# A change to a kernel

A Trainium2 kernel in raw Bass. Each change is traced through the code before it is run; then its result is given, and at the end why.

## The inputs

From the reference program:

~~~python
kernel_name = 'mk_decoder_postln_d2_seqx_r8_729a65'
~~~

The reference program's inputs, by name, type and shape:

~~~text
x: float32 [4, 256, 256]
itok_BxS_13_99985: int32 [4, 256]
ctx_2048: float32 [4, 256, 256]
itok_BxS_0_1023: int32 [4, 256]
L0_attn_Wq: float32 [256, 256]
L0_attn_Wk: float32 [256, 256]
L0_attn_Wv: float32 [256, 256]
L0_attn_Wo: float32 [256, 256]
L0_ffn_U: float32 [8, 256, 64]
L0_ffn_V: float32 [8, 64, 256]
L0_ffn_W1: float32 [256, 256]
L0_ffn_b1: float32 [256]
L0_ffn_W2: float32 [256, 8]
L0_ffn_b2: float32 [8]
L1_attn_proj_in_w: float32 [256, 256]
L1_attn_proj_in_b: float32 [256]
L1_attn_proj_out_w: float32 [256, 256]
L1_attn_proj_out_b: float32 [256]
L1_attn_A: float32 [256, 16]
L1_attn_B_w: float32 [16, 256]
L1_attn_C_w: float32 [256, 16]
L1_attn_D_param: float32 [256]
L1_xattn_W_kvc: float32 [256, 64]
L1_xattn_W_dq: float32 [256, 96]
L1_xattn_W_uq: float32 [96, 2048]
L1_xattn_W_qr: float32 [96, 1024]
L1_xattn_W_uk: float32 [64, 2048]
L1_xattn_W_kr: float32 [64, 64]
L1_xattn_W_uv: float32 [64, 2048]
L1_xattn_W_o: float32 [2048, 256]
L1_ffn_gate_w: float32 [16, 256]
L1_ffn_w_gate: float32 [16, 176, 256]
L1_ffn_w_up: float32 [16, 176, 256]
L1_ffn_w_down: float32 [16, 256, 176]
~~~

## The kernel

This version passes the check below. Parts that the changes do not touch are left out, as marked.

~~~python
def build(nc, d, out):
    import numpy as np
    from concourse import mybir
    from contextlib import ExitStack
    f32, f32r, bf16 = mybir.dt.float32, mybir.dt.float32r, mybir.dt.bfloat16
    i32, u16 = mybir.dt.int32, mybir.dt.uint16
    ALU = mybir.AluOpType
    ACT = mybir.ActivationFunctionType
    AX = mybir.AxisListType.X
    B, S, D = 4, 256, 256
    P = 128
    T = B * S
    NT = T // P
    DC = D // P
    HALF = 512
    NH = 16
    NPAIR = NH // 2
    PAD = 32
    HD0 = 16
    EPS = 1e-5
    QC, KVC = 96, 64
    MLA_SCALE = float((128 + 64) ** -0.5)
    ST = 16
# ... lines 24 to 32 left out
    RING = {"a4_": 5}
# ... lines 34 to 39 left out
    with ctx:
# ... lines 41 to 43 left out
        def sem(name):
            if name not in sems:
                sems[name] = ctx.enter_context(nc.semaphore(name))
            return sems[name]
        x_tok = sb("x_tok", [P, NT, D])
        xT = sb("xT", [P, DC, T])
        with nc.sbuf_tensor("A", [P, 16384], f32) as A:
# ... lines 51 to 53 left out
        C = sb("C", [P, 8192])
# ... lines 55 to 57 left out
        ident = sb("ident", [P, P])
# ... lines 59 to 69 left out
        vecs = sb("vecs", [P, 8, 2])
        rows = sb("rows", [1, 8 + 256 + 128])
        small = sb("small", [P, 12, 128])
# ... lines 73 to 76 left out
        w2s = sb("w2s", [P, DC, 8])
        pieces = sb("pieces", [P, NT, 48])
# ... lines 79 to 85 left out
        bank = [psum[:, i, :] for i in range(8)]
        def view(t, at, shape, dt=None):
            n = 1
            for k in shape[1:]:
                n *= k
            v = t[0:shape[0], at:at + n]
            if len(shape) == 3:
                v = v.rearrange("p (a b) -> p a b", a=shape[1])
            if len(shape) == 4:
                v = v.rearrange("p (a b c) -> p a b c", a=shape[1], b=shape[2])
            return v
# ... lines 97 to 101 left out
        distance = [ctx_flat[:, 1664:1920], view(C, 4096, [P, 256])]
        qk_tok = view(A, 0, [P, NT, 2 * NH * PAD])
        qT = view(A, 8192, [P, 4, T])
        kT = view(A, 12288, [P, 4, T])
        oT = qT
        o_tok = view(A, 0, [P, NT, D])
        oN = view(A, 12288, [P, DC, T])
        wqk = view(C, 0, [P, DC, 2 * D])
        wv = view(C, 1024, [P, DC, D])
        wo = view(C, 3072, [P, DC, D])
        v_sum = view(C, 5376, [P, NT, NH * VW]).rearrange("p i (h w) -> p i h w", w=VW)
# ... lines 113 to 117 left out
        w1 = view(C, 5376, [P, DC, D])
        vT = view(C, 5888, [P, DC, 512])
        uw = view(C, 6912, [P, 4, D])
        causal = sb("causal", [P, P])
        causal_b = sb("causal_b", [P, P], bf16)
        w_uqT = view(A, 8192, [P, NH, QC])
        w_ukT = view(A, 9728, [P, NH, KVC])
        w_uvT = view(A, 10752, [P, NH, KVC])
        w_o = view(A, 11776, [P, NH, D])
        row_copy = view(C, 0, [P, 2, 512])
        tid_f = view(C, 3584, [P, T])
        emask = [view(C, 1024 + 512 * e, [P, 512]).bitcast(bf16) for e in range(E0)]
        tid_i = tid_f.bitcast(i32)
        lt_tmp = view(C, 4608, [P, 512]).bitcast(bf16)
        free_T = probsT[:, :, :, :, :].rearrange("p a b c d -> p (a b c d)")
        free_P = probs[:, :, :, :].rearrange("p a b c -> p (a b c)")
        pinT = view(free_T, 0, [P, DC, D])
        poutT = view(free_T, 512, [P, DC, D])
        Cw2 = view(free_T, 1024, [P, DC, P])
        hid_parts0 = view(A_rounded, 0, [P, 8, 2, HALF])
        hid0 = view(free_T, 0, [P, 4, HALF])
# ... lines 139 to 144 stand in the diff
        x_p = view(A, 2048, [P, NT, D])
        hs = view(A, 4096, [P, 2 * DC * 4, 2 * S]).rearrange("p (h c j) t -> p h c j t", h=2, c=DC)
        scaled = view(A, 12288, [P, 4, 1024]).rearrange("p r (i d) -> p r i d", i=4)
        zT = [view(free_P, 0, [P, HALF]), view(C, 3584, [P, HALF])]
        half_bias = view(free_P, 1024, [P, D])
        zsel = view(C, 2560, [P, 4, 32])
        qm = view(A, 8192, [P, 2 * NH, S])
        om = view(A, 0, [P, NPAIR, T])
        keys_a = view(C, 0, [P, T])
        keys_b = view(C, 1024, [P, T])
        kv_tok = view(C, 2048, [P, NT, KVC])
        wqr_raw = view(C, 3584, [QC, NPAIR, P])
        wqr_swp = view(C, 4608, [QC, NPAIR, P])
        w_dq = view(C, 5632, [P, DC, QC])
        w_kvc = view(C, 5824, [P, DC, P])
        w_kr = view(C, 6080, [KVC, 2, P])
        tab_kc = view(C, 6336, [P, S])
        tab_ks = view(C, 6592, [P, S])
        iota4 = view(C, 6848, [P, 256])
        ropes = view(C, 7104, [P, 2, 512])
# ... lines 165 to 167 left out
        qc_parts = view(parts, 6144, [QC, 2, T])
        x0_parts = view(parts, 6144, [P, 2, DC, T])
# ... lines 170 to 176 left out
        x_parts = view(parts, 0, [P, 2, DC, T])
        gu_parts = view(parts, 4096, [P, 2, 2, GU])
        down_parts = view(parts, 6144, [P, 3, 2, DN])
        hid_parts = view(parts, 7680, [P, HID, 2, HALF])
        cw_rows = view(A, 8192, [P, T])
        silu1 = view(A, 9216, [P, 2, HALF])
        hid1 = view(A, 10240, [P, 2, HALF])
        raw = [view(C, (GU + DN) * r, [P, GU + DN]) for r in range(RAW)]
        def bc(ap, n, dim=1):
            v = ap.unsqueeze(dim)
            shape = list(v.shape)
            shape[dim] = n
            return v.broadcast_to(shape)
        LOADS = {
            "ld_first": ("wqk",), "ld_wv": ("wv",), "ld_rope": ("rope",), "ld_square": ("ident", "causal"),
            "ld_const": ("x_tok", "tid"), "ld_decay": ("decay",),
            "ld_out": ("wo",), "ld_fold": ("w_uqT", "w_ukT", "w_uvT", "w_o"), "ld_ctx": ("ctxT",),
# ... lines 194 to 199 stand in the diff
        def loaded(eng, *names):
            for g in sorted({GROUP[n] for n in names}):
                eng.wait_ge(sem(g), 16 * len(LOADS[g]))
        def scan_unit(n):
            return n // 4 % 4, n // 16, n % 4
        SCAN_UNITS = 2 * ST
        def scale_tokens(eng, n, tiles, scale_op, done):
# ... lines 207 to 212 left out
            for i in tiles:
                at = ST * (4 * half + i) + 4 * q + j
                last = scale_op(scaled[:, n % 4, i, :], x_p[:, 4 * half + i, :], small[:, 3, at:at + 1])
# ... lines 216 to 258 left out
        def _(sp):
            def load(name, dst, src=None):
                sp.dma_start(dst, d[name] if src is None else src).then_inc(sem(GROUP[name]), 16)
# ... lines 262 to 264 left out
            load("wqk", wqk)
            load("wv", wv)
            load("rope", rope[:, :, :, :])
            load_x(1, slice(2 * P, 4 * P))
            load("ident", ident[:, :])
            load("causal", causal[:, :])
            load_x(2, slice(4 * P, T))
            load("decay", decay[:, :, :])
            load("x_tok", x_tok[:, :, :])
            load("tid", tid_i, d["tid"].partition_broadcast(P))
            load("wo", wo)
            load("ctxT", ctxT[:, :, :, :])
            load("w2s", w2s[:, :, :])
            load("vecs", vecs[:, :, :])
            load("rows", rows[:, :])
            load("wBT", wBT[:, :, :])
            load("seg", seg_i[:, :])
            load("wgateT", wgateT[:, :, :])
            load("sel_e", sel_e[:, :].bitcast(u16))
            sp.wait_ge(sem("fin"), NT)
            load("w1", w1)
            load("vT", vT)
            load("uw", uw)
            load("w_uqT", w_uqT)
            load("w_ukT", w_ukT)
# ... lines 290 to 295 stand in the diff
            load("half_bias", half_bias, d["half_bias"].partition_broadcast(P))
            sp.wait_ge(sem("fin"), 3 * NT)
            load("wqr_raw", wqr_raw)
            load("wqr_swp", wqr_swp)
            load("w_dq", w_dq)
            load("w_kvc", w_kvc)
            load("w_kr", w_kr)
            load("tab_kc", tab_kc)
            load("tab_ks", tab_ks)
            load("iota4", iota4)
            sp.wait_ge(sem("k_tok"), 1)
            load("tab_qc", tab_qc)
            load("tab_qs", tab_qs)
            load("reset", reset)
# ... lines 310 to 319 left out
        def _(pe):
            mm = pe.matmul
            def product3(o, left, right, first, last):
                for n, (l, r) in enumerate(((0, 0), (1, 0), (0, 1))):
                    ins = mm(o, left[l], right[r], start=first and n == 0, stop=last and n == 2,
                             skip_group_check=True)
# ... lines 326 to 380 left out
            def turn(i):
# ... lines 382 to 384 left out
                for w in range(2):
                    for c in range(4):
                        at = NH * PAD * w + c * P
# ... lines 388 to 409 left out
            def row_scores(o, qt):
# ... lines 411 to 418 left out
                for g in range(4):
                    diagonal = psum[:, g, 0:2 * keys].rearrange("p (c k) -> p c k", c=2)[:, :, qt * P:keys]
                    last = mm(diagonal, ident_b[:, :], bc(causal_b[:, :], 2), start=False, stop=True,
                              skip_group_check=True)
# ... lines 423 to 441 left out
            def apply0(o):
                b, c0 = oct_at(o)
                pe.wait_ge(sem("a0_cut"), 2 * (o + 1))
                for cc in range(2):
                    for kt in range(2):
                        probs_of = expT0[o % 2] if kt == 0 else expT1[o % 2]
                        queries = (2 - kt) * P
                        for g in range(4):
                            at = (2 * g + cc) * queries
# ... lines 451 to 530 left out
            def up(k):
# ... lines 532 to 536 left out
                for r in range(2):
                    for c in range(DC):
                        mm(o, ctx_parts[:, r, DC * e + c, fc * P:(fc + 1) * P], x_parts[:, 0, c, hh],
                           start=(r == 0 and c == 0), stop=False)
                pe.wait_ge(sem("r_xlo"), 2 * (half + 1))
                for c in range(DC):
                    last = mm(o, ctx_parts[:, 0, DC * e + c, fc * P:(fc + 1) * P], x_parts[:, 1, c, hh],
# ... lines 544 to 561 left out
            loaded(pe, "w1", "w2s", "vT", "uw", "rows")
            def hidden(half):
                for c in range(DC):
# ... lines 565 to 567 left out
                    proj(bank[6 * half + c][:, :], w1, c * P, half).then_inc(sem("f_h"), 1)
            def low_rank(k):
                if k < 2:
                    pe.wait_ge(sem("r_mul"), 15 + k)
                elif k < 4:
                    pe.wait_ge(sem("f_hT"), k - 1)
                if k >= 4:
                    pe.wait_ge(sem("f_vx"), k - 3)
# ... lines 576 to 591 stand in the diff
                    pe.wait_ge(sem("fold_out"), f - 1)
                for p in range(4 * f, 4 * f + 4) if f < 2 else range(2 * f - 4, 2 * f - 2):
                    for j in range(2):
                        h = 2 * p + j
                        if f < 2:
                            at = (p % 4) * P + (1 - j) * KVC
                            last = mm(o[0:QC, at:at + KVC], w_uqT[:, h, :], w_ukT[:, h, :],
                                      start=True, stop=True)
                        else:
                            last = mm(o[KVC * j:KVC * j + KVC, (p % 2) * D:(p % 2 + 1) * D],
                                      w_uvT[:, h, :], w_o[:, h, :], start=True, stop=True)
# ... lines 603 to 614 stand in the diff
            logits(0)
            final(1, range(4, NT), out1)
            low_rank(2)
# ... lines 618 to 628 stand in the diff
                    low_rank(k + 3)
            def out2(i, o):
                pe.wait_ge(sem("f_vx"), 4 * (i // 4 + 1))
                pe.wait_ge(sem("f_bc_s"), 8)
                for c in range(4):
                    last = mm(o, vxa[:, c, i * P:(i + 1) * P], uw[:, c, :], start=(c == 0), stop=(c == 3))
                return last
            close(2, out2)
            loaded(pe, "pinT", "wBT", "Cw2", "poutT")
# ... lines 638 to 641 left out
            def step_sizes(half):
                pe.wait_ge(sem("s_xpT"), 2 * (half + 1))
                o = bank[(2, 7)[half]]
                for i in range(4):
                    at = (4 * half + i) * P
                    for c in range(DC):
                        last = mm(o[:, ST * i:ST * (i + 1)], xpT[:, c, at:at + P], wBT[:, c, :],
                                  start=(c == 0), stop=(c == DC - 1))
                last.then_inc(sem("s_pre"), 1)
            def tokens_back(half):
                for w in range(2):
                    o = bank[((3, 0), (4, 5))[half][w]]
                    for i in range(2):
                        at = (4 * half + 2 * w + i) * P
                        for c in range(DC):
                            last = pe.transpose(o[:, (2 * i + c) * P:(2 * i + c + 1) * P],
                                                xpT[:, c, at:at + P], ident[:, :])
# ... lines 659 to 678 left out
            def outputs(half):
                pe.wait_ge(sem("s_zT"), half + 1)
                for c in range(DC):
                    o = bank[(4, 2)[half] + c]
                    mm(o[:, :], Cw2[:, c, :], zT[half], start=True, stop=True).then_inc(sem("s_y"), 1)
# ... lines 684 to 801 left out
            def scores4(u, o):
# ... lines 803 to 807 left out
                for j in range(2):
                    last = mm(o3[:, j, :], qm[:, query_slot(NPAIR * b + p) + j, qt * P:(qt + 1) * P],
                              (keys_a, keys_b)[j][:, b * S:(b + 1) * S], start=True, stop=True,
                              skip_group_check=True)
                return last
            def apply4(g, o):
                b = g // 8
                for kc in range(2):
                    for j in range(2):
                        last = mm(o[KVC * j:KVC * j + KVC, 0:S], kv_tok[:, 2 * b + kc, :],
                                  probsT[:, g % 2, kc, j, :], start=(kc == 0), stop=(kc == 1),
                                  skip_group_check=True)
# ... lines 820 to 832 left out
            def gate_up(k):
# ... lines 834 to 839 left out
                for w, name in enumerate(("m_g", "m_u")):
                    if k == 1 and w == 1:
                        pe.wait_ge(sem("m_sub"), 1)
                    for dc in range(DC):
                        at = (DC * w + dc) * P
# ... lines 845 to 889 left out
        def _(dve):
            tt, ts, stt, cp = dve.tensor_tensor, dve.tensor_scalar, dve.scalar_tensor_tensor, dve.tensor_copy
            chain = [0]
            def link(ins):
                chain[0] += 1
                ins.then_inc(sem("dve_chain"), 1)
                dve.wait_ge(sem("dve_chain"), chain[0])
            def residual(k, i, scale, place):
                dve.wait_ge(sem("fin"), NT * k + i + 1)
                if i == 0:
                    if k == 0:
                        loaded(dve, "x_tok")
                    else:
                        dve.wait_ge(sem("ln_t"), 4 * k)
                stt(x_tok[:, i, :], x_tok[:, i, :], scale, place(i), ALU.mult, ALU.add
                    ).then_inc(sem("ln_r"), 1)
                dve.wait_ge(sem("ln_r"), 8 * k + i + 1)
                link(dve.bn_stats(stats[:, i, :], x_tok[:, i, :]))
                dve.bn_aggr(meanvar[:, i, :], stats[:, i, :]).then_inc(sem("ln_v"), 1)
            def normalise(k, i):
                dve.wait_ge(sem("ln_v"), 8 * k + i + 1)
                dve.wait_ge(sem("ln_rstd"), 2 * k + i // 4 + 1)
                ts(x_tok[:, i, :], x_tok[:, i, :], meanvar[:, i, 0:1], rstd[:, i:i + 1],
                   ALU.subtract, ALU.mult).then_inc(sem("ln_x"), 1)
            def norm(k, scale, place, before=None, between=None):
# ... lines 915 to 921 left out
                    if before:
                        before(i)
                    residual(k, i, scale, place)
                if between:
                    between()
# ... lines 927 to 933 stand in the diff
                tt(sh(0), lg, bc(col, w, 2), ALU.add).then_inc(sem(n + "sub"), 1)
# ... lines 935 to 941 stand in the diff
                b3 = small_b[:, :].rearrange("p (i w) -> p i w", w=16)
                rest = small[:, 10, :].rearrange("p (i w) -> p i w", w=16)
                for j in range(2):
                    link(cp(b3, cur))
                    link(cp(pieces[:, :, 16 * j:16 * j + 16], b3))
                    link(tt(rest, cur, pieces[:, :, 16 * j:16 * j + 16], ALU.subtract))
                    cur = rest
                cp(pieces[:, :, 32:48], rest).then_inc(sem(n + "pieces"), 1)
            def attention(n, causal_keys, ring, extra=None):
                U = 2 * B * NPAIR
                for u in range(U + LAG[n] + 2):
# ... lines 953 to 955 left out
                    if u < U:
# ... lines 957 to 961 left out
                        if not causal_keys:
                            if u >= RING[n]:
                                dve.wait_ge(sem(n + "tr"), u - RING[n] + 1)
                            tt(probs_slot(n, u), s3, bc(mask_m[:, 2 * (u // 16) + u % 2, :], 2), ALU.add
# ... lines 966 to 978 left out
            def low_part0(i):
                dve.wait_ge(sem("operand_hi"), i + 1)
                name, whole, both = SPLIT0[i]
                tt(both[:, 1], whole, both[:, 0].bitcast(f32), ALU.subtract).then_inc(sem("operand_lo"), 1)
# ... lines 983 to 1000 left out
            for i in range(2, NT):
                rotate(i)
                if i == 2:
                    loaded(dve, "ident")
                    cp(ident_b[:, :], ident[:, :]).then_inc(sem("const_b"), 1)
                    cp(causal_b[:, :], causal[:, :]).then_inc(sem("const_b"), 1)
            def expert_masks(step):
# ... lines 1008 to 1014 left out
                elif step in (3, 5):
                    e = step // 2
                    stt(emask[e], tid_f, float(PER_EXPERT * e), lt_tmp, ALU.is_ge, ALU.mult).then_inc(sem("emask"), 1)
# ... lines 1018 to 1059 left out
            def low_of_x(q):
# ... lines 1061 to 1063 left out
                tt(four(x_parts[:, 1, :, cols]), ln_bank(0, q)[:, :].rearrange("p (i c t) -> p c i t", i=2, c=2),
# ... lines 1065 to 1069 left out
            def product_of(k):
# ... lines 1071 to 1073 left out
                tt(hid0[:, k % 4, :], silu0[:, k % 4, :], bank[k % 4][:, :], ALU.mult).then_inc(sem("r_mul"), 1)
            def low_of_hidden(k):
                dve.wait_ge(sem("r_hi"), k + 1)
                tt(hid_parts0[:, k % 8, 1, :], hid0[:, k % 4, :], hid_parts0[:, k % 8, 0, :].bitcast(f32), ALU.subtract
# ... lines 1078 to 1094 left out
                low_of_hidden(k - 3)
            for k in range(13, 16):
                low_of_hidden(k)
            for i in range(4, NT):
                residual(1, i, 1.0, fin_bank)
# ... lines 1100 to 1106 stand in the diff
                dve.wait_ge(sem("f_v"), k + 1)
                dve.wait_ge(sem("f_bc_s"), k + 1)
                tt(vxa[:, c, half * HALF:(half + 1) * HALF], bc_s[:, k % 2, :], bank[(2 + k) % 4][:, :],
                   ALU.mult).then_inc(sem("f_vx"), 1)
            norm(2, 1.0, fin_bank)
            dve.wait_ge(sem("decayed"), 1)
            def step_done(half):
                cols = slice(64 * half, 64 * (half + 1))
                dve.wait_ge(sem("s_soft"), half + 1)
                tt(small[:, 3, cols], small[:, 2, cols], small[:, 1, cols], ALU.add).then_inc(sem("s_delta"), 1)
            def scan(m):
# ... lines 1118 to 1123 left out
                for b in range(2):
                    at = slice(b * S, (b + 1) * S)
                    last = dve.tensor_tensor_scan(
                        hs[:, G % 2, c, j, at], decay[:, c, 4 * q + j:4 * q + j + 1].broadcast_to([P, S]),
                        bank[m % 4][:, at], 0.0, ALU.mult, ALU.add)
                last.then_inc(sem("s_scan"), 1)
            def merge(half):
                for c in range(DC):
                    dve.wait_ge(sem("s_y"), 2 * half + c + 1)
                    x = xpT[:, c, half * HALF:(half + 1) * HALF]
                    y = bank[(4, 2)[half] + c][:, :]
                    stt(x, x, vecs[:, 2, c:c + 1], y, ALU.mult, ALU.add).then_inc(sem("s_yT"), 1)
# ... lines 1136 to 1138 left out
            def query_low(half):
                hh = slice(half * HALF, (half + 1) * HALF)
                dve.wait_ge(sem("operand_hi"), QC_AT + half + 1)
                tt(qc_parts[:, 1, hh], latent_bank(half)[0:QC, :], qc_parts[:, 0, hh].bitcast(f32), ALU.subtract
                   ).then_inc(sem("operand_lo"), 1)
            def window_mask(i):
                dve.wait_ge(sem("squared"), i + 1)
                ts(mask_m[:, i, :], distance[i % 2], 20.0, NEG, ALU.is_gt, ALU.mult).then_inc(sem("mask"), 1)
            def rotate_pair(n):
# ... lines 1148 to 1152 left out
                tt(ropes[:, n % 2, S:2 * S], rope[:, S:2 * S], tab_qs, ALU.mult).then_inc(sem("q_mul"), 1)
# ... lines 1154 to 1158 left out
            for m in range(2 * SCAN_UNITS):
# ... lines 1160 to 1174 left out
                if m == 57:
                    query_low(0)
                    loaded(dve, "tab_qc", "tab_qs")
                if m in (60, 62):
                    rotate_pair((m - 60) // 2)
                if m == 39:
                    loaded(dve, "seg")
# ... lines 1182 to 1197 left out
                if u == LATENTS_AT:
                    query_low(1)
            rotate_pair(2)
            rotate_pair(3)
            dve.wait_ge(sem("mask"), 2)
# ... lines 1203 to 1209 stand in the diff
                last = dve.max(top8[:, i, :], sc3[:, i, :])
            link(last)
            thr = top8[:, :, TOPK - 1].unsqueeze(2).broadcast_to([P, NT, NE])
            link(tt(r3(4), sc3, thr, ALU.is_gt))
            link(tt(r3(5), sc3, thr, ALU.is_equal))
            link(dve.tensor_reduce(small[:, 11, 24:32], r3(4), axis=AX, op=ALU.add))
            loaded(dve, "reset")
            link(dve.tensor_tensor_scan(small[:, 6, :], reset[:, :], small[:, 5, :], 0.0, ALU.mult, ALU.add))
            link(tt(r3(7), r3(6), bc(small[:, 11, 24:32], NE, 2), ALU.add))
            link(stt(small[:, 8, :], small[:, 7, :], float(TOPK), small[:, 5, :], ALU.is_le, ALU.mult))
            link(tt(small[:, 9, :], small[:, 8, :], small[:, 4, :], ALU.add))
            link(tt(small[:, 9, :], small[:, 9, :], small[:, 3, :], ALU.mult))
            split("m_", 9)
            def low_part(k):
                dve.wait_ge(sem("m_hi"), k + 1)
                tt(hid_parts[:, k % HID, 1, :], hid1[:, k % 2, :], hid_parts[:, k % HID, 0, :].bitcast(f32),
                   ALU.subtract).then_inc(sem("m_lo"), 1)
            for k in range(2 * FCH):
# ... lines 1228 to 1232 left out
                tt(hid1[:, k % 2, :], silu1[:, k % 2, :], bank[2 + k % 2][:, :], ALU.mult
# ... lines 1234 to 1237 left out
                tt(hid1[:, k % 2, :], hid1[:, k % 2, :], cw_rows[:, half * HALF:(half + 1) * HALF], ALU.mult
# ... lines 1239 to 1252 left out
            for i in range(NT):
                dve.wait_ge(sem("ln_v"), 40 + i + 1)
                dve.wait_ge(sem("ln_rstd"), 10 + i // 4 + 1)
                ts(x_tok[:, i, :], x_tok[:, i, :], meanvar[:, i, 0:1], rstd[:, i:i + 1],
                   ALU.subtract, ALU.mult).then_inc(sem("ln_x"), 1)
        @block.scalar
        def _(act):
            af = act.activation
            def ln_out(k, half, quarters=None):
                for q in quarters or (2 * half, 2 * half + 1):
# ... lines 1263 to 1266 left out
                    af(dst, src, ACT.Copy).then_inc(sem("ln_xT"), 1)
            def attention(n, causal_keys, ring, out_of, extra=None):
                U = 2 * B * NPAIR
                for u in range(U + LAG[n] + 3 + 2 * AT_ONCE[n]):
# ... lines 1271 to 1273 left out
                    if u < U:
# ... lines 1275 to 1279 left out
                        for j in range(2):
                            slot = probs_slot(n, u)[:, j, 0:keys]
                            scores = bank[ring[u % len(ring)]][:, j * 256:j * 256 + keys] if causal_keys else slot
                            last = af(slot, scores, ACT.Exp,
                                      bias=neg_max[:, u % RING[n], j:j + 1],
# ... lines 1285 to 1287 left out
                    if G is not None:
                        act.wait_ge(sem(n + "av"), G + 1)
                        dst, src = out_of(G)
                        af(dst, src, ACT.Copy).then_inc(sem(n + "oT"), 1)
                    if extra:
                        extra(u)
            for name, whole, both in SPLIT0:
# ... lines 1295 to 1298 left out
                af(both[:, 0], whole, ACT.Copy).then_inc(sem("operand_hi"), 1)
# ... lines 1300 to 1318 left out
            def half_of_rows(o):
                act.wait_ge(sem("a0_s1"), o + 1)
                af(row_copy, psum[:, 2:4, :], ACT.Copy).then_inc(sem("a0_half"), 1)
# ... lines 1322 to 1338 left out
            for i in range(NT):
                act.wait_ge(sem("oN_t"), i + 1)
                af(oN[:, :, i * P:(i + 1) * P], bank[2 + i % 2][:, 0:D].rearrange("p (c t) -> p c t", c=DC), ACT.Copy
# ... lines 1342 to 1348 left out
            def high_of(k):
# ... lines 1350 to 1352 left out
                af(hid_parts0[:, k % 8, 0, :], hid0[:, k % 4, :], ACT.Copy).then_inc(sem("r_hi"), 1)
# ... lines 1354 to 1356 left out
                silu_of(k)
                if 2 <= k < 13:
                    high_of(k - 2)
                if k == 13:
                    ln_out(1, 0)
# ... lines 1362 to 1376 stand in the diff
                if f < 2:
                    af(qk_fold[:, 4 * f:4 * f + 4, :], o[0:QC, :].rearrange("p (a b) -> p a b", a=4),
                       ACT.Copy, scale=MLA_SCALE).then_inc(sem("fold_out"), 1)
# ... lines 1380 to 1385 stand in the diff
                    act.wait_ge(sem("f_vx"), k - 1)
                af(bc_s[:, k % 2, :], bank[6 + k % 2][:, :], ACT.Copy).then_inc(sem("f_bc_s"), 1)
            ln_out(2, 0)
            def projected(half):
                for c in range(DC):
                    act.wait_ge(sem("s_xp"), 2 * half + c + 1)
                    af(xpT[:, c, half * HALF:(half + 1) * HALF], bank[4 * half + c][:, :], ACT.Identity,
                       bias=vecs[:, 1, c:c + 1]).then_inc(sem("s_xpT"), 1)
            def softplus(half):
                cols = slice(64 * half, 64 * (half + 1))
                three = lambda r: small[:, r, cols].rearrange("p (i w) -> p i w", i=4)
# ... lines 1397 to 1399 left out
                af(three(2), pre, ACT.Relu)
                act.wait_ge(sem("s_sp"), 2 * half + 1)
                af(small[:, 0, cols], small[:, 0, cols], ACT.Exp, scale=-1.0).then_inc(sem("s_sp"), 1)
                act.wait_ge(sem("s_sp"), 2 * half + 2)
                af(small[:, 1, cols], small[:, 0, cols], ACT.Ln, bias=1.0).then_inc(sem("s_soft"), 1)
            def sums_out(half):
# ... lines 1406 to 1408 left out
                af(zT[half], bank[6 + half][:, :], ACT.Copy
                   ).then_inc(sem("s_zT"), 1)
            def latents_out(half):
                hh = slice(half * HALF, (half + 1) * HALF)
                act.wait_ge(sem("k_lat"), half + 1)
                af(keys_b[0:64, hh], bank[4 + half][0:64, :], ACT.Copy).then_inc(sem("k_latT"), 1)
                af(keys_a[64:128, hh], bank[4 + half][64:128, :], ACT.Copy).then_inc(sem("k_latT"), 1)
            def ropes_out(half, r):
# ... lines 1417 to 1419 left out
                af(ropes[:, r, :], bank[5 - r][:, :], ACT.Copy).then_inc(sem("kr_out"), 1)
# ... lines 1421 to 1424 left out
            def squared_distance(i):
                if i >= 2:
                    act.wait_ge(sem("mask"), i - 1)
                af(distance[i % 2], iota4, ACT.Square, scale=-1.0, bias=seg_f[:, i:i + 1]).then_inc(sem("squared"), 1)
            def latent_pair(n):
                lat = q_banks(n)[1]
                at = query_slot(n)
                act.wait_ge(sem("q_l"), n + 1)
                af(qm[0:64, at + 1, :], lat[0:64, 0:S], ACT.Copy)
                af(qm[64:128, at, :], lat[64:128, 0:S], ACT.Copy).then_inc(sem("q_lat"), 1)
# ... lines 1435 to 1437 left out
            for n in range(SCAN_UNITS):
# ... lines 1439 to 1441 left out
                if n == 2:
                    for w in range(2):
                        act.wait_ge(sem("s_xp_t"), 3 + w)
                        af(x_p[:, 4 + 2 * w:6 + 2 * w, :], bank[4 + w][:, :].rearrange("p (i d) -> p i d", i=2),
                           ACT.Copy).then_inc(sem("x_p"), 1)
# ... lines 1447 to 1452 left out
                if n == 7:
                    act.wait_ge(sem("k_tok"), 1)
                    af(kv_tok, bank[4][:, :].rearrange("p (i c) -> p i c", i=NT), ACT.Copy).then_inc(sem("k_tokT"), 1)
# ... lines 1456 to 1496 left out
            for half in range(2):
# ... lines 1498 to 1500 left out
                af(x_parts[:, 0, :, hh], xT[:, :, hh], ACT.Copy).then_inc(sem("operand_hi"), 1)
            act.wait_ge(sem("m_sub"), 1)
            af(small[:, 1, :], small[:, 0, :], ACT.Exp).then_inc(sem("m_e"), 1)
# ... lines 1504 to 1508 left out
            def high_part(k):
# ... lines 1510 to 1512 left out
                af(hid_parts[:, k % HID, 0, :], hid1[:, k % 2, :], ACT.Copy).then_inc(sem("m_hi"), 1)
# ... lines 1514 to 1519 left out
            for half in range(2):
                act.wait_ge(sem("m_cw"), half + 1)
                af(cw_rows[:, half * HALF:(half + 1) * HALF], bank[6 + half][:, :], ACT.Copy
# ... lines 1523 to 1528 left out
        def _(pool):
            step = [0]
            def link(ins):
                step[0] += 1
                ins.then_inc(sem("pool_chain"), 1)
                pool.wait_ge(sem("pool_chain"), step[0])
            def rstd_of(k, halves=(0, 1)):
                for half in halves:
                    s = slice(4 * half, 4 * half + 4)
                    pool.wait_ge(sem("ln_v"), 8 * k + 4 * half + 4)
                    link(pool.tensor_scalar(veps[:, s], meanvar[:, s, 1], EPS, 1.0, ALU.add, ALU.mult))
                    pool.tensor_tensor(rstd[:, s], veps[:, s], minus_half[:, s], ALU.pow
                                       ).then_inc(sem("ln_rstd"), 1)
            def attention(n, causal_keys, extra=None):
                for u in range(2 * B * NPAIR):
# ... lines 1544 to 1547 left out
                    for j in range(2):
                        pr = probs_slot(n, u)[:, j, 0:keys]
                        last = pool.tensor_scalar(pr, pr, row_rec[:, u % RING[n], j:j + 1], 1.0, ALU.mult, ALU.mult)
                    last.then_inc(sem(n + "norm"), 1)
            heads = qk_tok.rearrange("p i (h w) -> p i h w", w=PAD)
            pool.memset(v_sum[:, :, :, HD0], 1.0)
            for i in range(NT):
                last = pool.memset(heads[:, i, :, HD0:PAD], 0.0)
# ... lines 1556 to 1561 stand in the diff
                pool.tensor_tensor(heads[:, i, :, 0:HD0], straight, swapped, ALU.add).then_inc(sem("roped"), 1)
            def both_parts(parts_of, w):
                link(pool.tensor_copy(parts_of[:, 0], w))
                return pool.tensor_tensor(parts_of[:, 1], w, parts_of[:, 0].bitcast(f32), ALU.subtract)
            for o in range(OCTS):
# ... lines 1567 to 1571 left out
                if 1 <= o < 5:
                    if o == 1:
                        loaded(pool, "ctxT")
# ... lines 1575 to 1578 left out
            for k in range(16):
# ... lines 1580 to 1583 left out
                pool.tensor_tensor(hid0[:, k % 4, :], hid0[:, k % 4, :], emask[e][:, half * HALF:(half + 1) * HALF],
                                   ALU.mult).then_inc(sem("r_hid"), 1)
            rstd_of(1, (1,))
            link(pool.memset(zsel, 0.0))
# ... lines 1588 to 1590 left out
            pool.wait_ge(sem("fold_out"), 2)
# ... lines 1592 to 1615 left out
            def add_pair(n):
                at = query_slot(n)
# ... lines 1618 to 1683 left out
def laid_out(x):
    import numpy as np
    f = np.float32
    a = {k: np.asarray(v) for k, v in x.items()}
# ... lines 1688 to 1692 left out
    o["xT"] = chunks(X.T)
    o["wqk"] = chunks(np.concatenate([a["L0_attn_Wq"].T, a["L0_attn_Wk"].T], axis=1))
    o["wv"] = chunks(a["L0_attn_Wv"].T)
    o["wo"] = chunks(a["L0_attn_Wo"].T)
    fr = np.arange(256, dtype=f)[:, None] * (1.0 / 10000.0 ** (np.arange(0, 16, 2, dtype=f) / 16)).astype(f)
    emb = np.concatenate([fr, fr], axis=-1)
    sgn = np.where(np.arange(16) < 8, -1, 1).astype(f)[None, :]
    o["rope"] = np.stack([np.cos(emb).astype(f), sgn * np.sin(emb).astype(f)]).reshape(2, 2, 128, 16).transpose(2, 0, 1, 3)
    o["ident"] = np.eye(128, dtype=f)
    neg = -(np.array([1e30], f).view(np.uint32) & np.uint32(0xFFFF0000)).view(f)[0]
    k = np.arange(128)
    o["causal"] = np.where(k[None, :] > k[:, None], neg, 0).astype(f)
    o["tid"] = a["itok_BxS_13_99985"].reshape(1024).astype(np.int32)
# ... lines 1706 to 1710 left out
    o["w1"] = chunks(a["L0_ffn_W1"])
    o["vT"] = chunks(a["L0_ffn_V"].reshape(512, 256).T)
    o["uw"] = chunks(a["L0_ffn_U"].transpose(0, 2, 1).reshape(512, 256))
    o["w2s"] = chunks(a["L0_ffn_W2"])
# ... lines 1715 to 1720 stand in the diff
    o["decay"] = chunks(a["L1_attn_A"])
    o["pinT"] = chunks(a["L1_attn_proj_in_w"].T)
    o["poutT"] = chunks(a["L1_attn_proj_out_w"].T)
    o["wBT"] = chunks(a["L1_attn_B_w"].T)
    o["half_bias"] = a["L1_attn_proj_out_b"]
# ... lines 1726 to 1731 stand in the diff
    r = np.arange(64)
    swp = (r + 32) % 64
    wqr = a["L1_xattn_W_qr"].reshape(96, 16, 64)
    o["wqr_raw"] = wqr.reshape(96, 8, 128)
    o["wqr_swp"] = wqr[:, :, swp].reshape(96, 8, 128)
    o["w_dq"] = chunks(a["L1_xattn_W_dq"])
    o["w_kvc"] = chunks(np.tile(a["L1_xattn_W_kvc"], (1, 2)))
    kr = a["L1_xattn_W_kr"]
    o["w_kr"] = np.stack([np.tile(kr, (1, 2)), np.tile(kr[:, swp], (1, 2))], axis=1)
    inv = (1.0 / 10000.0 ** (np.arange(32, dtype=f) / 32)).astype(f)
    ang = np.arange(256, dtype=f)[:, None] * inv
    c, s = np.cos(ang).T.astype(f), np.sin(ang).T.astype(f)
    o["tab_kc"] = np.concatenate([c, c, c, c])
    o["tab_ks"] = np.concatenate([-s, s, -s, s])
# ... lines 1746 to 1748 left out
    o["iota4"] = np.tile(np.arange(256, dtype=f) + 4, (128, 1))
    o["reset"] = np.tile((np.arange(128) % 16 != 0).astype(f), (128, 1))
# ... lines 1751 to 1754 left out
    o["experts"] = np.concatenate([transposed(a["L1_ffn_w_gate"]), transposed(a["L1_ffn_w_up"]),
                                   by_chunk(a["L1_ffn_w_down"].transpose(0, 2, 1))], axis=2)
    return {k: np.ascontiguousarray(v) for k, v in o.items()}
# ... lines 1758 to 1769 left out
~~~

## The check

Each version is built for the chip and then run in the instruction-level simulator with its race detector on. The run must end, and the outputs must be finite and agree with the reference within bounds. A version can fail by a data race, a semaphore race, a deadlock, NaN or inf, wrong values, a read of memory that it has not written, or a refusal by the build. The simulator fills memory that was never written with NaN and refuses most reads of bytes that still belong to an earlier tile.

## Change 1, to the kernel above

~~~diff
--- before.py
+++ after.py
@@ -139,6 +139,9 @@
         ctx_parts = view(parts, 4096, [P, 2, B * DC, 256])
         silu0 = probs[:, 0:4].rearrange("p r a b -> p r (a b)")
         h1T = [view(C, at, [P, T]) for at in (0, 3584)]
+        logitsT = [view(C, at, [8, HALF]) for at in (3072, 4608)]
+        alphaT = view(A, 0, [PAD, T])
+        sel_k = view(A, 1024, [PAD, 4, P])
         bc_s = view(A, 2048, [P, 2, HALF])
         vxa = view(A, 4096, [P, 4, T])
         xpT = view(A, 0, [P, DC, T])
@@ -194,6 +197,7 @@
             "ld_ffn": ("w1", "vT", "uw", "w2s", "vecs", "rows", "wBT", "seg", "wgateT", "sel_e"),
             "ld_scan": ("pinT", "poutT", "Cw2", "half_bias"),
             "ld_latent": ("wqr_raw", "wqr_swp", "w_dq", "w_kvc", "w_kr", "tab_kc", "tab_ks", "iota4"),
+            "ld_sel": ("sel_k",),
             "ld_tabs": ("tab_qc", "tab_qs", "reset"),
         }
         GROUP = {name: g for g, names in LOADS.items() for name in names}
@@ -290,6 +294,7 @@
             load("w_uvT", w_uvT)
             load("w_o", w_o)
             sp.wait_ge(sem("fin"), 2 * NT)
+            load("sel_k", sel_k)
             load("pinT", pinT)
             load("poutT", poutT)
             load("Cw2", Cw2)
@@ -576,16 +581,13 @@
                 proj(bank[(2 + k) % 4][:, :], vT, (k % 4) * P, k // 4).then_inc(sem("f_v"), 1)
             def mixing(k):
                 c, half = k % 4, k // 4
-                pe.wait_ge(sem("f_alpha"), 1)
-                if k >= 2:
+                if k < 2:
+                    loaded(pe, "sel_k")
+                    pe.wait_ge(sem("f_alTs"), k + 1)
+                else:
                     pe.wait_ge(sem("f_bc_s"), k - 1)
-                for i in range(4):
-                    for j in range(2):
-                        at = 8 * (4 * half + i) + 2 * c + j
-                        last = mm(bank[6 + k % 2][64 * j:64 * j + 64, i * P:(i + 1) * P],
-                                  small[:, 5, at:at + 1].broadcast_to([P, 64]), ident[:, :],
-                                  start=True, stop=True, skip_group_check=True)
-                last.then_inc(sem("f_bc"), 1)
+                mm(bank[6 + k % 2][:, :], sel_k[:, c, :], alphaT[:, half * HALF:(half + 1) * HALF],
+                   start=True, stop=True).then_inc(sem("f_bc"), 1)
             def fold(f):
                 o = bank[6 + f % 2]
                 if f >= 2:
@@ -603,12 +605,23 @@
                 last.then_inc(sem("fold"), 1)
             def logits(half):
                 pe.wait_ge(sem("f_hT"), 2 * (half + 1))
-                for i in range(4 * half, 4 * half + 4):
-                    o = bank[4][:, 8 * i:8 * i + 8]
-                    for c in range(DC):
-                        mm(o, h1T[c][:, i * P:(i + 1) * P], w2s[:, c, :], start=(c == 0), stop=False)
-                    last = mm(o, rows[0:1, 264:264 + P], rows[0:1, 0:8], start=False, stop=True)
-                return last
+                for c in range(DC):
+                    last = mm(bank[4 + half][0:8, :], w2s[:, c, :], h1T[c][:, half * HALF:(half + 1) * HALF],
+                              start=(c == 0), stop=(c == DC - 1))
+                last.then_inc(sem("f_lgT"), 1)
+            def logits_by_token():
+                pe.wait_ge(sem("f_lgb"), 2)
+                for i in range(NT):
+                    last = pe.transpose(bank[4][:, 8 * i:8 * i + 8], logitsT[i // 4][:, (i % 4) * P:(i % 4 + 1) * P],
+                                        ident[0:8, 0:8])
+                last.then_inc(sem("f_lg"), 1)
+            def weights_by_head():
+                pe.wait_ge(sem("f_alpha"), 1)
+                pe.wait_ge(sem("fold_out"), 6)
+                for i in range(NT):
+                    last = pe.transpose(bank[6 + i // 4][0:PAD, (i % 4) * P:(i % 4 + 1) * P], pieces[:, i, 0:PAD],
+                                        ident[:, :])
+                last.then_inc(sem("f_alT"), 1)
             hidden(0)
             low_rank(0)
             low_rank(1)
@@ -618,11 +631,14 @@
             low_rank(3)
             ln_transposes(1, 1)
             hidden(1)
-            logits(1).then_inc(sem("f_lg"), 1)
+            logits(1)
             loaded(pe, "w_uqT", "w_ukT", "w_uvT", "w_o")
-            for f in range(6):
+            for f in range(2):
                 fold(f)
-            pe.wait_ge(sem("fold_out"), 6)
+            logits_by_token()
+            for f in range(2, 6):
+                fold(f)
+            weights_by_head()
             for k in range(8):
                 mixing(k)
                 if 1 <= k < 5:
@@ -927,7 +943,7 @@
                 for i in range(4, NT):
                     normalise(k, i)
             fin_bank = lambda i: bank[6 + i % 2][:, 0:D]
-            def softmax_small(n, lg, w, e_row):
+            def softmax_small(n, lg, w, result):
                 sh = lambda r: small[:, r, 0:NT * w].rearrange("p (i w) -> p i w", w=w)
                 col = small[:, 11, 0:NT]
                 link(dve.tensor_reduce(col, lg, axis=AX, op=ALU.max, negate=True))
@@ -935,7 +951,7 @@
                 dve.wait_ge(sem(n + "e"), 1)
                 link(dve.tensor_reduce(small[:, 11, 8:16], sh(1), axis=AX, op=ALU.add))
                 link(dve.reciprocal(small[:, 11, 16:24], small[:, 11, 8:16]))
-                return tt(sh(e_row), sh(1), bc(small[:, 11, 16:24], w, 2), ALU.mult)
+                return tt(result, sh(1), bc(small[:, 11, 16:24], w, 2), ALU.mult)
             def split(n, row):
                 src = small[:, row, :].rearrange("p (i w) -> p i w", w=16)
                 cur = src
@@ -1100,7 +1116,8 @@
             for i in range(4, NT):
                 normalise(1, i)
             dve.wait_ge(sem("f_lg"), 1)
-            softmax_small("f_", bank[4][:, 0:64].rearrange("p (i w) -> p i w", w=8), 8, 5
+            dve.wait_ge(sem("pad_k"), 1)
+            softmax_small("f_", bank[4][:, 0:64].rearrange("p (i w) -> p i w", w=8), 8, pieces[:, :, 0:8]
                           ).then_inc(sem("f_alpha"), 1)
             for k in range(8):
                 c, half = k % 4, k // 4
@@ -1203,7 +1220,8 @@
             attention("a4_", False, (0, 1), rotate_next)
             norm(4, 1.0, fin_bank)
             dve.wait_ge(sem("m_lg"), 1)
-            link(softmax_small("m_", bank[3][:, 0:128].rearrange("p (i w) -> p i w", w=16), 16, 3))
+            link(softmax_small("m_", bank[3][:, 0:128].rearrange("p (i w) -> p i w", w=16), 16,
+                               small[:, 3, :].rearrange("p (i w) -> p i w", w=16)))
             sc3 = small[:, 3, :].rearrange("p (i w) -> p i w", w=16)
             r3 = lambda r: small[:, r, :].rearrange("p (i w) -> p i w", w=16)
             for i in range(NT):
@@ -1362,15 +1380,21 @@
             for k in range(11, 16):
                 high_of(k)
             loaded(act, "vecs")
-            for k in range(4):
-                c, half = k % 2, k // 2
-                if k == 2:
+            def logits_out(half):
+                act.wait_ge(sem("f_lgT"), half + 1)
+                af(logitsT[half], bank[4 + half][0:8, :], ACT.Identity, bias=vecs[0:8, 3, 0:1]).then_inc(sem("f_lgb"), 1)
+            for half in range(2):
+                if half:
                     ln_out(1, 1)
-                act.wait_ge(sem("f_h"), k + 1)
-                af(h1T[c][:, half * HALF:(half + 1) * HALF], bank[6 * half + c][:, :], ACT.Relu,
-                   bias=vecs[:, 0, c:c + 1]).then_inc(sem("f_hT"), 1)
-            act.wait_ge(sem("f_sub"), 1)
-            af(small[:, 1, 0:64], small[:, 0, 0:64], ACT.Exp).then_inc(sem("f_e"), 1)
+                for c in range(DC):
+                    act.wait_ge(sem("f_h"), 2 * half + c + 1)
+                    af(h1T[c][:, half * HALF:(half + 1) * HALF], bank[6 * half + c][:, :], ACT.Relu,
+                       bias=vecs[:, 0, c:c + 1]).then_inc(sem("f_hT"), 1)
+                logits_out(half)
+            af(small[:, 1, 0:1], small[:, 0, 0:1], ACT.Exp)
+            def weights():
+                act.wait_ge(sem("f_sub"), 1)
+                af(small[:, 1, 0:64], small[:, 0, 0:64], ACT.Exp).then_inc(sem("f_e"), 1)
             for f in range(6):
                 act.wait_ge(sem("fold"), f + 1)
                 o = bank[6 + f % 2]
@@ -1380,6 +1404,11 @@
                 else:
                     af(vo_fold[:, 2 * f - 4:2 * f - 2, :], o[:, :].rearrange("p (a b) -> p a b", a=2),
                        ACT.Copy).then_inc(sem("fold_out"), 1)
+                if f == 1:
+                    weights()
+            act.wait_ge(sem("f_alT"), 1)
+            for half in range(2):
+                af(alphaT[:, half * HALF:(half + 1) * HALF], bank[6 + half][0:PAD, :], ACT.Copy).then_inc(sem("f_alTs"), 1)
             for k in range(8):
                 act.wait_ge(sem("f_bc"), k + 1)
                 if k >= 2:
@@ -1556,6 +1585,7 @@
             link(last)
             pool.memset(heads[:, :, NH:2 * NH, HD0], 1.0).then_inc(sem("pads"), 1)
             link(pool.memset(minus_half[:, :], -0.5))
+            pool.memset(pieces[:, :, 8:PAD], 0.0).then_inc(sem("pad_k"), 1)
             for i in range(NT):
                 pool.wait_ge(sem("rope_read"), i + 1)
                 straight, swapped = (t.rearrange("p (h w) -> p h w", w=HD0) for t in turned[i % 2])
@@ -1715,6 +1745,7 @@
     vecs = np.zeros((128, 8, 2), f)
     vecs[:, 0] = a["L0_ffn_b1"].reshape(2, 128).T
     vecs[:, 1] = a["L1_attn_proj_in_b"].reshape(2, 128).T
+    vecs[:8, 3, 0] = a["L0_ffn_b2"]
     vecs[:, 2] = a["L1_attn_D_param"].reshape(2, 128).T
     o["vecs"] = vecs
     o["rows"] = np.concatenate([a["L0_ffn_b2"], a["L1_attn_proj_out_b"], np.ones(128, f)])[None]
@@ -1726,6 +1757,10 @@
     cw = np.zeros((4, 32, 256), f)
     cw[:, :4] = a["L1_attn_C_w"].T.reshape(4, 4, 256).transpose(1, 0, 2)
     o["Cw2"] = cw.reshape(128, 2, 128)
+    sel_k = np.zeros((32, 4, 128), f)
+    for k in range(8):
+        sel_k[k, k // 2, 64 * (k % 2):64 * (k % 2 + 1)] = 1
+    o["sel_k"] = sel_k
     o["sel_e"] = np.tile(np.repeat(np.eye(16, dtype=f), 8, axis=1), (3, 1)).astype(np.uint16) * np.uint16(0x3F80)
     o["seg"] = a["itok_BxS_0_1023"].reshape(8, 128).T.astype(np.int32)
     o["wgateT"] = chunks(a["L1_ffn_gate_w"].T)
~~~

### Trace

1. Hunks in order.
- Views: `logitsT` at C 3072 and 4608, [8,512]; `alphaT` at A 0..1024, 32 partitions; `sel_k` at A 1024..1536.
- LOADS gains `ld_sel`; the load is issued after `fin` reaches 2*NT.
- `mixing`: one matmul instead of eight, waiting on `f_alTs`.
- PE: `logits` writes bank 4 or 5 as [8,512] (`f_lgT`); new `logits_by_token` (`f_lgb` to `f_lg`) and `weights_by_head` (`f_alpha`, `fold_out` to `f_alT`).
- PE order: folds 0-1, token logits, folds 2-5, head weights.
- DVE: `softmax_small` takes a result AP; the f_ call writes `pieces[:, :, 0:8]` after `pad_k`; the m_ call gets row 3.
- ACT: `logits_out`, a one-element Exp, `weights()` after fold 1, then the alphaT copies.
- Pool: memset of pieces 8:32, incrementing `pad_k`.
- Host: bias in `vecs[:8,3,0]`; `sel_k` built.

2. Who held A 0..1536 before `sel_k`? `hid_parts0` covers A 0..8192 and is read by PE for the expert output. The DMA sits behind `sp.wait_ge(sem("fin"), 2 * NT)`, the count of both finals of stage 1. `final(1, range(4,NT), out1)` is the last of them, so the reads are over. `bc_s` starts at A 2048 and `vxa` at 4096, both outside. `xpT` (A 0..2048) is written only behind `s_xp`, which PE increments after the mixing matmuls; the Trainium skill (TensorE page) states that matmuls complete in program order. Closed.

3. `logitsT[0]`, C 3072..3584, lies over `wo`, which was consumed before `fin` NT. `emask` with four experts covers 1024..3072, so it stops short. `logitsT[1]`, C 4608..5120, lies over `lt_tmp`, used in the mask steps alongside `tid_f`, whose place `h1T[1]` already takes earlier on the same ACT queue. `w1` starts at 5376. `wqr_swp` arrives at 4608 after `fin` 3*NT. The printed C views do not collide.

4. Banks. Logits half 0: bank 4 rows 0..7. ACT copies them out (`f_lgb` 1). Half 1: bank 5, written after `f_hT` 4, which ACT reaches only after `ln_out(1, 1)`, so any layer-norm transpose held there has been read. `logits_by_token` overwrites bank 4 columns 0..63 after `f_lgb` 2. In the old code bank 4 also stayed live across `ln_transposes(1, 1)`. `weights_by_head` waits for `fold_out` 6, so banks 6 and 7 are drained. `mixing(0)` takes bank 6 after `f_alTs` 1, `mixing(1)` bank 7 after 2, and k=2 waits for `f_bc_s` 1. For k=4, half 1 of alphaT is covered by the earlier wait for 2. Closed.

5. Is there a cycle? ACT gives `f_lgb` 2 before its fold loop. PE folds 0 and 1 need nothing from ACT's loop, then PE gives `f_lg`. DVE gives `f_sub`. ACT, after folds 0 and 1, waits for `f_sub`, then gives `f_e`. PE fold 2 waits for `fold_out` 1, fold 3 for 2, fold 4 for 3; the third follows `weights()`, which only needs DVE. After folds, PE waits for `f_alpha`, which DVE gives after `f_e`. ACT waits for `f_alT` only after six folds. No cycle.

6. Shapes and values. Transpose input [8,128] with `ident[0:8, 0:8]` gives [128,8]. `pieces[:, i, 0:32]` gives [32,128]. Columns 8..31 are zeroed by Pool before DVE's `pad_k` wait, and `f_alpha` follows it. Matmul: `sel_k[:, c, :]` is [32,128], moving is [32,512], and output is 512 fp32, one bank. Head k=2c+j reaches rows 64j..64j+63 of chunk c, which matches the old `8*i + 2*c + j`. The bias moves from a matmul row into Identity's bias, the same sum. `vecs` is loaded on ACT first. Closed.

7. The added line `af(small[:, 1, 0:1], small[:, 0, 0:1], ACT.Exp)` looks like an early activation-table switch. Who writes `small[:, 0, 0:1]` before it? The printed writers of row 0: `tt(sh(0), ...)` in `softmax_small`, which for f_ is still to come, and the softplus and m_ uses, both later. Pool's early memsets cover `v_sum`, `heads`, `minus_half` and `pieces`; none covers `small`, and no load names it. The old first printed reader of row 0, the f_ Exp, stood behind `act.wait_ge(sem("f_sub"), 1)`; the new one stands before that wait. Omitted lines could hold an earlier writer, but none is printed. So the read takes never-written bytes, NaN in the simulator, in all 128 partitions.

8. If a hidden writer existed, is the same read ordered against the coming DVE write? The DVE write follows `f_lg`, then PE, then `f_lgb` 2. That increment belongs to `logits_out(1)`, one instruction before the dummy Exp. The Exp itself increments nothing, and nothing PE does up to `f_lg` waits on a later ACT increment: folds 0 and 1 take no wait on ACT's `fold_out`. The WAR pair on `small[:, 0, 0]` is therefore unordered: a race as well. The dummy's output `small[:, 1, 0]` is rewritten by ACT's later Exp before DVE reads it.

9. Weighing. Buffers, banks, semaphore counts and head mapping hold. The dummy Exp carries at least these faults: a source nothing printed has written, and no order against DVE's `tt(sh(0), ...)`. The read happens first, on every schedule, well before DVE's write, since two folds and eight transposes lie between. The forecast is a failure on the unwritten read, with the data race as the next candidate.

Verdict before the run: it reads memory that it has not written, or goes out of bounds (chance of passing: 8 in 100).

### Result

The version failed with a data race.

~~~text
RaceCondition: Single-core race (core 0)
WRITE(small) without proper synchronization with prior op READ(small) which is Activation instruction #128, but this WRITE is only synchronized with Activation instructions through #127.
Prior Instruction I-7148 : ACT Activation out=[dt.float32@small_set+128:[[1536, 128], [1, 1]]] in=[dt.float32@small_set:[[1536, 128], [1, 1]], 0, 1, 0] func=ActivationFunctionType.Exp 
Current Instruction I-5196 : DVE TensorTensor wait:S[dve_chain]>=28 out=[dt.float32@small_set:[[1536, 128], [1, 64]]] in=[dt.float32@psum_set+2048:[[4096, 128], [1, 64]], dt.float32@small_set+1408:[[1536, 128], [1, 8], [0, 8]]] op=AluOpType.add  update:S[f_sub]++1
~~~

## Trying a fix

Step 8 holds: the dummy Exp, I-7148, Activation #128, reads `small[:, 0, 0:1]`, while I-5196, DVE's `tt(sh(0), ...)`, is ordered only through #127, `logits_out(1)`. The repair reads loaded `vecs` and puts Exp before that increment, which orders its output too; no other printed line repeats the slip.

~~~diff
--- before.py
+++ after.py
@@ -1391,6 +1391,7 @@
                     af(h1T[c][:, half * HALF:(half + 1) * HALF], bank[6 * half + c][:, :], ACT.Relu,
                        bias=vecs[:, 0, c:c + 1]).then_inc(sem("f_hT"), 1)
+                if half:
+                    af(small[:, 1, 0:1], vecs[:, 3, 0:1], ACT.Exp)
                 logits_out(half)
-            af(small[:, 1, 0:1], small[:, 0, 0:1], ACT.Exp)
             def weights():
                 act.wait_ge(sem("f_sub"), 1)
~~~

`vecs` is loaded before this point and its row 3 is filled by the host, so the input is finite and has no later writer. `f_lgb` 2 now follows the Exp, and through `f_lg` and `f_sub` it orders DVE's write and ACT's rewrite of row 1. No count, wait or space changes. The remaining risk is a fault in the change's other buffers or left-out lines that this race hid; a pass is likely. Chance of passing: 85 in 100.

The patched version passed the check.

The run confirms that the patched version passes the check; it was not run on a chip. The patch cures the fault and keeps the early Exp. In exchange `logits_out(1)`, and with it PE's `logits_by_token`, now stands behind the dummy. Changing only the source to `vecs` would already remove the bytes shared with DVE's write, but not those of row 1 that ACT's later Exp rewrites; neither half was run alone.

## Why change 1 failed

The deciding rule, which the message states, is that a write needs order after another engine's earlier read of the same bytes. Before the change ACT's Exp of row 0 stood behind `act.wait_ge(sem("f_sub"), 1)`, after DVE's write.

By the code a chip would not be harmed: the raced value feeds only `small[:, 1, 0:1]`, which ACT's real Exp overwrites before `f_e` releases DVE. No chip run is shown.

The trace in hindsight. Step 8 found the exact pair and the missing order; step 9 ranked it second. Step 7 went wrong with "So the read takes never-written bytes". It inferred an unwritten source from printed lines alone, after admitting that omitted lines could hold a writer. The run reported no such read. The patched version cannot settle whether a hidden writer exists, since its dummy reads loaded `vecs`.

Step 9's "The read happens first, on every schedule" was not shown. Its timing argument, "two folds and eight transposes lie between", gives no order between a read and a later write. What the printed code did prove was step 8: no increment stands on the dummy, and DVE's write waits on none after it. That should have been the forecast.

Step 3's "four experts" used an `E0` that is not printed; it was an inference. Step 4 cleared bank 5 only of layer-norm transposes; other users of that bank in lines left out were not traced, so its "Closed" was an inference too. The patched version keeps both placements and passed.

To carry over. When a dummy activation is added to warm a table, check both its operands against every engine's later writes, its own included, and its output against their later reads too, since an instruction placed after the last increment that the later instruction's engine waits for, directly or through another engine's wait, is covered by no wait, even if its result is discarded. Rank a race proved by printed increments above an unwritten read inferred from writers not seen.
